# A change to a kernel

A Trainium2 kernel in raw Bass. Each change is traced through the code before it is run; then its result is given, and at the end why.

## The inputs

From the reference program:

~~~python
kernel_name = 'mk_seq_preln_d1_jaxref_r4_7d0c1f'
~~~

The reference program's inputs, by name, type and shape:

~~~text
L0_attn_dense: float32 [4, 1024, 256]
L0_attn_adj_rows: int32 [32768]
L0_attn_adj_cols: int32 [32768]
L0_attn_adj_vals: float32 [32768]
L0_attn_wq: float32 [256, 64]
L0_attn_wk: float32 [256, 64]
L0_attn_wv_w: float32 [256, 256]
L0_attn_wv_b: float32 [256]
L0_attn_qkv_w: float32 [256, 1536]
L0_attn_out_w: float32 [512, 256]
L0_attn_out_b: float32 [256]
L0_attn_conv_w: float32 [8, 1, 33, 1]
L0_ffn_Wr: float32 [8, 256]
L0_ffn_W1: float32 [8, 1024, 256]
L0_ffn_W2: float32 [8, 256, 1024]
L0_ffn_W3: float32 [8, 1024, 256]
~~~

## The kernel

This version passes the check below. Parts that the changes do not touch are left out, as marked.

~~~python
import numpy as np
import concourse.bass as bass
from concourse import mybir
from contextlib import ExitStack
F32 = mybir.dt.float32
F32R = mybir.dt.float32r
I32 = mybir.dt.int32
BF16 = mybir.dt.bfloat16
F16 = mybir.dt.float16
ACT = mybir.ActivationFunctionType
ALU = mybir.AluOpType
AX = mybir.AxisListType
P = 128
B, N, D = 4, 1024, 256
TOK = B * N
NT = TOK // P
NT0 = N // P
KD = D // P
H, DH, LM = 8, 64, 64
HP = H // 2
PER_LM = N // LM
# ... lines 22 to 24 left out
EDGES = 32768
EC = EDGES // P
# ... lines 27 to 32 left out
class Mine:
# ... lines 34 to 38 left out
    def did(self, instruction):
        self.n += 1
        return instruction.then_inc(self.semaphore, 1)
    def settle(self):
        self.engine.wait_ge(self.semaphore, self.n)
    def step(self, instruction):
        self.did(instruction)
        self.settle()
# ... lines 47 to 54 left out
        self.IDENT, self.PS = t["IDENT"], t["PS"]
# ... lines 56 to 59 left out
        self.IDXG, self.VP = sb("IDXG", [P, EC], I32), sb("VP", [P, EC])
        self.RHI, self.RLO = sb("RHI", [P, EC]), sb("RLO", [P, EC])
        self.e_in = sem("e_in")
        self.mine = t["chain_v"]
# ... lines 64 to 70 left out
        mine = self.mine.on(dve)
# ... lines 72 to 74 left out
        mine.step(dve.scalar_tensor_tensor(out=self.IDX2[:], in0=self.RMIN[:], scalar=float(N), in1=self.CMIN[:],
                                           op0=ALU.mult, op1=ALU.add))
# ... lines 77 to 94 left out
        mine = self.mine
# ... lines 96 to 104 left out
def attention(nc, t, dense, w, edges, edge_in, vs_at):
    X, XN, VAL, XT0, XG, PS = t["X"], t["XN"], t["VAL"], t["XT0"], t["XG"], t["PS"]
    IDENT = t["IDENT"]
    held = []
    with ExitStack() as ctx:
# ... lines 110 to 129 left out
        RSTD = sb("RSTD", [P, NT])
# ... lines 131 to 166 left out
        w_in = {k: sem("in_" + k) for k in ("wqk", "wt", "late")}
        chain_v, made = t["chain_v"], t["made"]
# ... lines 169 to 179 left out
        v_done, vs_ready, cv_done, rt_ready = sem("v_done"), sem("vs_ready"), sem("cv_done"), sem("rt_ready")
# ... lines 181 to 195 left out
        bank = lambda b: PS[:, b, :]
        two = lambda b: PS[:, b:b + 2, :].rearrange("p b n -> p (b n)")
        half = lambda h: slice(DH * (h % 2), DH * (h % 2) + DH)
        def sync(sp):
# ... lines 200 to 210 left out
            sp.dma_start(BAND[:], bass.AP(padded.tensor, 0, [[1, P], [padded.shape[1], H], [1, BAND_W]]))\
                .then_inc(w_in["late"], 16)
            sp.dma_start(WO[:], w["wo"].rearrange("(c p) n -> p c n", p=P)).then_inc(w_in["late"], 16)
            sp.dma_start(OB[:], w["ob"].partition_broadcast(P)).then_inc(w_in["late"], 16)
        def gpsimd(pool):
            pool.memset(IDENT[:], 0.0).then_inc(made, 1)
# ... lines 217 to 234 left out
            for g in range(8):
                pool.wait_ge(rstd_ready, g + 1)
                for m in range(0 if g >= 4 else 2, 4):
                    i, o = tile_no(g, m), 4 * g + m
                    pool.tensor_scalar(tile_of(XN, i), tile_of(X, i), MV[:, o, 0:1], RSTD[:, o:o + 1],
                                       ALU.subtract, ALU.mult).then_inc(xn_p, 1)
        def vector(dve):
# ... lines 242 to 266 left out
            def centred(u):
# ... lines 268 to 270 left out
                dve.tensor_scalar(XLR[:, u, :], bank(u)[:, 0:D], LMV[:, u, 0:1], None, ALU.subtract).then_inc(lm_ready, 1)
# ... lines 272 to 305 left out
            for h in range(2):
                rows = slice(DH * h, DH * h + DH)
                dve.tensor_copy(RECM[rows, :, h], R2[rows, 2, :]).then_inc(recm_ready, 1)
# ... lines 309 to 311 left out
            dve.tensor_reduce(PAIRMX[:, 0:1], R2[:, 0, :], AX.X, ALU.max).then_inc(pair_ready, 1)
            dve.wait_ge(fold_done, 3)
            dve.tensor_reduce(PAIRMX[0:LM, 1:2], bank(2)[0:LM, 0:2 * B * HP], AX.X, ALU.max).then_inc(pair_ready, 1)
# ... lines 315 to 338 left out
            dve.tensor_reduce(R3[:, 0, 0:1], two(4), AX.X, ALU.max, negate=True).then_inc(s3_max, 1)
# ... lines 340 to 355 left out
            def conv_out(i):
                dve.wait_ge(co_done, i + 1)
                dve.tensor_tensor(XG[:, i, :], bank(4 + i % 2)[:, 0:D], OB[:], ALU.add).then_inc(co_ready, 1)
# ... lines 359 to 362 left out
            for s in range(NSTEP):
# ... lines 364 to 367 left out
                elif ph == 1:
                    mine.settle()
                    dve.scalar_tensor_tensor(out=POLY[:], in0=product(1), scalar=0.25, in1=C4[:], op0=ALU.mult,
                                             op1=ALU.add).then_inc(pinv_v, 1)
# ... lines 372 to 377 left out
                if s in S3_AT:
                    c = S3_AT[s]
                    dve.wait_ge(s3_done, c + 1)
                    dve.tensor_reduce(R3[:, 0, c:c + 1], two(4), AX.X, ALU.max, negate=True).then_inc(s3_max, 1)
# ... lines 382 to 397 left out
                if s - 1 in CO_AT:
                    if s - 1 == min(CO_AT):
                        dve.wait_ge(w_in["late"], 48)
# ... lines 401 to 409 left out
        def scalar(act):
# ... lines 411 to 422 left out
            def normalise(g):
                act.wait_ge(rstd_ready, g + 1)
                for m in range(2):
                    i, o = tile_no(g, m), 4 * g + m
                    act.activation(tile_of(XN, i), tile_of(X, i), ACT.Identity, bias=NMR[:, o:o + 1],
                                   scale=RSTD[:, o:o + 1]).then_inc(xn_a, 1)
            def values(i):
                act.wait_ge(v_done, i + 1)
                act.activation(VS[:, i, :], bank(V_BANK[i]), ACT.Copy).then_inc(vs_ready, 1)
# ... lines 432 to 437 left out
            for c in range(HP):
                act.wait_ge(qk_done, c + 1)
                act.wait_ge(ql_ready, c + 1)
                act.activation(KL[:, c, :], bank((6, 7, 0, 1)[c])[:, B * LM:2 * B * LM], ACT.Copy,
                               scale=1.0 / PER_LM).then_inc(kl_ready, 1)
# ... lines 443 to 446 left out
            for i, dst in enumerate((MK, MQ)):
                act.wait_ge(fold_done, i + 1)
                for k in range(KD):
                    act.activation(dst[:, k, :].rearrange("p (c r j) -> p r c j", c=HP, r=2),
                                   PS[:, 4 + 2 * k:6 + 2 * k, 0:HP * LM].rearrange("p r (c j) -> p r c j", c=HP),
                                   ACT.Copy, scale=DH ** -0.5 if i else 1.0).then_inc(fold_ready, 1)
# ... lines 453 to 455 left out
            act.activation(P3[:, 0, :], two(4), ACT.Exp, bias=R3[:, 0, 0:1], accum_out=R3[:, 1, 0:1]).then_inc(s3_exp, 1)
            product = lambda b: bank(b)[:, 0:HP * LM].rearrange("p (c j) -> p c j", j=LM)
            for s in range(NSTEP):
                it, ph = divmod(s, 3)
                if ph == 2:
                    act.wait_ge(pinv_done, s + 1)
                    if it < ITERS - 1:
                        act.activation(Y[:], product(0), ACT.Copy).then_inc(pinv_a, 1)
                    act.activation(ZT[:], product(1), ACT.Copy).then_inc(pinv_a, 1)
# ... lines 465 to 475 left out
                if s in PT_AT:
                    c, h = PT_AT[s]
                    act.wait_ge(pt_done, 2 * c + h + 1)
                    act.activation(P3T[:, 4 * h:4 * h + 4, P * c:P * c + P],
                                   bank(6).rearrange("p (t n) -> p t n", n=P), ACT.Copy).then_inc(pt_ready, 1)
                if s in AT_AT:
                    i = AT_AT[s]
                    act.wait_ge(at_done, i + 1)
                    act.activation(AT[:, :, P * i:P * i + P], bank(7).rearrange("p (c n) -> p c n", n=P),
                                   ACT.Copy).then_inc(at_ready, 1)
# ... lines 486 to 489 left out
                if s in CV_AT:
                    c = CV_AT[s]
                    act.wait_ge(cv_done, c + 1)
                    for u in range(2):
                        act.activation(RT[:, c, 512 * u:512 * u + 512], bank(4 + u), ACT.Copy).then_inc(rt_ready, 1)
                if s == F_AT + 1:
                    act.wait_ge(dfg_done, 2)
                    act.wait_ge(r3_ready, 1)
                    for c in (2, 3):
                        act.activation(F[:, c, :], bank(2 + c // 2)[:, D * (c % 2):D * (c % 2) + D], ACT.Copy,
                                       scale=R3[:, 2, c:c + 1]).then_inc(f_ready, 1)
            act.wait_ge(dfg_done, 3)
            act.activation(G[:, 2:4, :].rearrange("p c d -> p (c d)"), bank(3), ACT.Copy).then_inc(g_ready, 1)
        def tensor(pe):
            mm = pe.matmul
# ... lines 505 to 527 left out
            def values(i):
# ... lines 529 to 599 left out
            mm(bank(2)[:, 2 * P:2 * P + 1], ONER[:], ALLMX[:, 3:4], start=True, stop=True).then_inc(fold_done, 1)
# ... lines 601 to 623 left out
            for s in range(NSTEP):
# ... lines 625 to 648 left out
                if s in S1_AT:
# ... lines 650 to 652 left out
                    for k in range(KD):
                        last = mm(bank(2 + i % 2), XT0[:, k, P * i:P * i + P], MQ[:, k, :],
                                  start=(k == 0), stop=(k == 1))
                    last.then_inc(s_done, 1)
                if s in PT_AT:
# ... lines 658 to 662 left out
                    for j in range(4):
                        n = 4 * h + j
                        last = pe.transpose(bank(6)[:, P * j:P * j + P], P3[:, c % 2, P * n:P * n + P], IDENT[:])
                    last.then_inc(pt_done, 1)
                if s in AT_AT:
# ... lines 668 to 672 left out
                    for c in range(HP):
                        last = pe.transpose(bank(7)[:, P * c:P * c + P], P1[:, i % 3, P * c:P * c + P], IDENT[:])
                    last.then_inc(at_done, 1)
                for i in V_AT.get(s, ()):
                    if i == 7:
                        pe.wait_ge(s_shift, NT0 + 2)
                    values(i)
                if s in CV_AT:
# ... lines 681 to 683 left out
                    else:
                        pe.wait_ge(vs_ready, NT0)
                        pe.wait_ge(s3_exp, HP)
                        pe.wait_ge(w_in["late"], 48)
                    for n in range(NT0):
                        last = band(c, n)
                    last.then_inc(cv_done, 1)
                for c in D_AT.get(s, ()):
                    pe.wait_ge(pt_ready, 2 * HP)
                    for n in range(NT0):
                        for h in (2 * c, 2 * c + 1):
                            last = part(bank(6)[half(h), LM * c:LM * c + LM], VS[:, n, DH * h:DH * h + DH],
                                        P3T[:, n, LM * h:LM * h + LM], start=(n == 0), stop=(n == NT0 - 1))
                    if c == HP - 1:
                        last.then_inc(dfg_done, 1)
                if s == TURN_AT:
                    edges.turn(pe, 2)
                if s == F_AT:
                    pe.wait_ge(df_ready, 1)
                    pe.wait_ge(edges.edge_ready, 1)
                    for h in range(H):
                        c = h // 2
                        last = mm(bank(2 + c // 2)[half(h), (c % 2) * D:(c % 2) * D + D], DT[half(h), c, :],
# ... lines 707 to 714 left out
            for h in range(H):
                c = h // 2
                last = mm(bank(2 + c // 2)[half(h), (c % 2) * D:(c % 2) * D + D], ZT[half(h), c, :],
# ... lines 718 to 722 left out
            pe.wait_ge(co_ready, NT0)
            pe.wait_ge(at_ready, NT0)
        def out_product(pe, i, read):
            if i >= 4:
                pe.wait_ge(read, i - 3)
            for c in range(HP):
                last = pe.matmul(PS[:, 4 + i % 4, 0:D], AT[:, c, P * i:P * i + P], G[:, c, :],
                                 start=(c == 0), stop=(c == HP - 1))
# ... lines 731 to 744 stand in the diff
def adjacency(nc, t, wq, wk, wvw, wvb, scores, wpack, edges, at, late):
    X, XN, VAL, XT0, XG, PS = t["X"], t["XN"], t["VAL"], t["XT0"], t["XG"], t["PS"]
    IDENT, AL, NAL, WSH, WSL, RAW = t["IDENT"], t["AL"], t["NAL"], t["WSH"], t["WSL"], t["RAW"]
    held = []
    def sem(name):
        held.append(nc.alloc_semaphore(name))
        return held[-1]
    IOTA, SEL, ZERO = late("IOTA", [P, R32]), late("SEL", [P, 4, NT0]), late("ZERO", [P, R32])
    NODE = late("NODE", [P, NT0])
    MNODE = late("MNODE", [P, NT0])
    AS, AP_, RED = late("AS", [P, R32]), late("AP_", [P, NT0]), late("RED", [P, 6])
    GOT = late("GOT", [P, NG, GC])
# ... lines 757 to 772 stand in the diff
    SC = at("SC", [P, 16, 512], ring0)
    wqk_in, wv_in = sem("inb_wqk"), sem("inb_wv")
    chain_v, chain_a, made = t["chain_v"], t["chain_a"], t["made"]
    o_done, xg_ready = sem("o_done"), sem("xg_ready")
    enc_ready, et_done, et_ready = sem("enc_ready"), sem("et_done"), sem("et_ready")
    q_done, q_ready, k_ready = sem("q_done"), sem("q_ready"), sem("k_ready")
    n_done, first_part, parts_ready, part_v = sem("n_done"), sem("first_part"), sem("parts_ready"), sem("part_v")
    sc_done, sc_a, sc_v, sc_out = sem("sc_done"), sem("sc_a"), sem("sc_v"), sem("sc_out")
# ... lines 781 to 790 left out
    bank = lambda b: PS[:, b, :]
    two = lambda b: PS[:, b:b + 2, :].rearrange("p b n -> p (b n)")
    UNITS = [(i, 0) for i in range(4)] + [(i, 1) for i in range(4)] + [(i, n) for i in range(4, NT0) for n in range(2)]
    score_bank = lambda u: (6, 7, 0, 1)[u % 4]
    k_bank, q_bank = (lambda b: (6, 1)[b % 2]), (lambda b: (7, 3)[b % 2])
    table = scores.rearrange("n (m o) -> (n m) o", o=1)
    of_act = lambda i: i % 16 in ON_ACT
    act_hots = lambda i: sum(of_act(n) for n in range(i + 1))
    slot = lambda i: i % RINGH
    EARLY = 5
    HIGH_AFTER = {16 * (RAW_AFTER + 1) + 4 * c + 5: c for c in range(EARLY)}
    ORDER = []
    for b in range(NHB):
# ... lines 804 to 810 stand in the diff
        dve.tensor_tensor(WSL[:, c, :], RAW[:, CW * c:CW * c + CW], WSH[:, c, :].bitcast(F32), ALU.subtract)\
            .then_inc(wl_first, 1)
    def sync(sp, values_used):
        sp.wait_ge(values_used, 2)
        for i in range(4):
            sp.dma_start(WQK[:, :, DH * i:DH * i + DH], (wq, wk)[i // 2].rearrange("(k p) n -> p k n", p=P))\
                .then_inc(wqk_in, 16)
# ... lines 818 to 820 left out
        def spread(b):
            if b >= 2:
                sp.wait_ge(hot_used, 16 * (b - 1))
            tiles = slice(GT + HB * b, GT + HB * b + HB)
            for i, src in enumerate((edges.col16, edges.row16)):
                sp.dma_start(BC[:, b % 2, i, :], src[tiles, :].rearrange("t p -> (t p)").partition_broadcast(P))\
                    .then_inc(bc_in[b % 2], 16)
        sp.wait_ge(edges.h16_out, 32)
        spread(0)
        spread(1)
        for u, (i, n) in enumerate(UNITS):
            sp.wait_ge((sc_a, sc_v)[u % 2], u // 2 + 1)
            sp.dma_start(scores[P * i:P * i + P, 512 * n:512 * n + 512], SC[:, u, :]).then_inc(sc_out, 16)
        for b in range(2, NHB):
            spread(b)
            if b == RAW_AFTER:
                sp.wait_ge(val_ready, 16)
                sp.dma_start(RAW[:], wpack[0:P, :]).then_inc(raw_in, 16)
    def gpsimd(pool, constants):
# ... lines 840 to 842 left out
        pool.iota(NODE[:], pattern=[[P, NT0]], base=0, channel_multiplier=1,
                  allow_small_or_imprecise_dtypes=True).then_inc(made, 1)
        pool.iota(MNODE[:], pattern=[[-P, NT0]], base=0, channel_multiplier=-1,
# ... lines 846 to 848 left out
        for q in range(4):
            pool.affine_select(out=SEL[:], in_=SEL[:], compare_op=ALU.not_equal, fill=1.0, base=-R32 * q,
                               pattern=[[-1, 4], [-4, NT0]], channel_multiplier=1).then_inc(made, 1)
            pool.wait_ge(made, 18 + q)
        pool.wait_ge(edges.edge_ready, 1)
        constants(pool)
        pool.wait_ge(sc_out, 16 * len(UNITS))
        for g in range(NG):
            if g >= NG // 2:
                pool.wait_ge(oh_ready, ORDER.index(("got", g - NG // 2)) + 1)
            for j in range(GC):
                pool.indirect_dma_start(GOT[:, g, j:j + 1], None, table,
                                        bass.IndirectOffsetOnAxis(ap=edges.IDXG[:, GC * g + j:GC * g + j + 1], axis=0))\
# ... lines 862 to 865 left out
        pool.partition_all_reduce(RED[:, 4:5], RED[:, 3:4], P, bass.bass_isa.ReduceOp.add).then_inc(allsum, 1)
    def vector(dve):
        mine = chain_v.on(dve)
        for i in range(NT0):
            dve.wait_ge(o_done, i + 1)
            dve.tensor_tensor(XG[:, i, :], XG[:, i, :], bank(4 + i % 4)[:, 0:D], ALU.add).then_inc(xg_ready, 1)
            if i % 2:
# ... lines 873 to 878 stand in the diff
            dve.scalar_tensor_tensor(out=QS[DH:P, cols], in0=bank(2 + 2 * n)[DH:P, :], scalar=DH ** -0.5,
                                     in1=QS[DH:P, cols].bitcast(F32), op0=ALU.mult, op1=ALU.subtract).then_inc(k_ready, 1)
# ... lines 881 to 896 stand in the diff
            dve.wait_ge(val_done, q + 1)
            dve.tensor_tensor(tiles_of(VAL, 2 * q, 2), bank(4 + q % 2).rearrange("p (t d) -> p t d", t=2),
                              bcast(WVB[:].unsqueeze(1), [P, 2, D]), ALU.add).then_inc(val_ready, 1)
            if q >= 4:
                dve.wait_ge(xt_done, q - 3)
                dve.tensor_tensor(tiles_of(XN, 2 * q, 2), tiles_of(XN, 2 * q, 2),
                                  XG[:, 2 * (q % 4):2 * (q % 4) + 2, :], ALU.add).then_inc(enc_ready, 1)
        def hot(i):
# ... lines 905 to 907 left out
            if i == 0:
                dve.wait_ge(sc_out, 16 * len(UNITS))
            if i >= RINGH:
                dve.wait_ge(hot_used, i + 1 - RINGH)
            dve.tensor_scalar(HOT[:, slot(i), :], BC[:, b % 2, n // 8, :], NODE[:, n % 8:n % 8 + 1], None,
                              ALU.is_equal).then_inc(hot_v, 1)
        def row_parts(group, tile, count):
            if group >= 2:
                dve.wait_ge(oh_used, group - 1)
            u, cs, shape = group % 2, slice(tile, tile + count), [P, count, R32]
            mine.did(dve.tensor_tensor(OHL[:, u, 0:count], bcast(edges.RLO[:, cs].unsqueeze(2), shape),
# ... lines 919 to 932 stand in the diff
                              bank(q_bank(b)), ALU.mult).then_inc(dot_read, 1)
            dve.wait_ge(dot_read, b + 1)
            dve.tensor_reduce(DOT[:, b % 2, :], PROD[:], AX.X, ALU.add).then_inc(dot_ready, 1)
            dve.wait_ge(dot_ready, b + 1)
        def gathered(g, group):
            dve.wait_ge(got[g % (NG // 2)], 16 * GC * (1 + g // (NG // 2)))
            weigh(group, GOT[:, g, :], GC * g, GC)
        dve.wait_ge(made, 16)
        group = 0
        for b in range(NHB):
            for n in range(16):
# ... lines 944 to 946 left out
                if i in (2, 5):
                    value_step(i // 5)
                if i - LAG in STEP_AFTER:
                    value_step(STEP_AFTER[i - LAG])
                if i == LATE_SUM:
                    mine.step(dve.scalar_tensor_tensor(out=X[:, 0:B, :], in0=XN[:, 0:B, :], scalar=2.0,
                                                       in1=X[:, 0:B, :], op0=ALU.mult, op1=ALU.add))
# ... lines 954 to 960 stand in the diff
                gathered(GROUP_AFTER[b], group)
# ... lines 962 to 968 stand in the diff
            gathered(g, group)
            group += 1
        weight_low(dve, 0)
        dve.wait_ge(a_done, 1)
        dve.tensor_copy(AS[:], bank(0)[:, 0:R32]).then_inc(as_ready, 1)
        dve.wait_ge(al_done, 1)
        mine.step(dve.tensor_copy(AP_[:], bank(1)[:, 0:NT0]))
        dve.tensor_reduce(RED[:, 0:1], AP_[:], AX.X, ALU.max).then_inc(mx_ready, 1)
# ... lines 977 to 984 left out
    def scalar(act):
        chain_a.on(act)
        for q in range(4):
            act.wait_ge(et_done, q + 1)
            act.activation(E0T[:, :, 256 * q:256 * q + 256], bank(q % 2).rearrange("p (k n) -> p k n", k=KD),
                           ACT.Copy).then_inc(et_ready, 1)
            if q % 2:
                n = q // 2
                for i, (dst, scale) in enumerate(((QS, DH ** -0.5), (KH, 1.0))):
                    act.wait_ge(q_done, 2 * n + i + 1)
                    act.activation(dst[:, 512 * n:512 * n + 512], bank(2 + 2 * n + i), ACT.Copy, scale=scale)\
                        .then_inc(q_ready, 1)
        for u in range(0, len(UNITS), 2):
# ... lines 998 to 1004 stand in the diff
            if i == ON_ACT[0]:
                act.wait_ge(sc_out, 16 * len(UNITS))
            if i >= RINGH:
                act.wait_ge(hot_used, i + 1 - RINGH)
            chain_a.did(act.activation(HOT[:, slot(i), :], BC[:, b % 2, n // 8, :], ACT.Abs,
                                       bias=MNODE[:, n % 8:n % 8 + 1]))
            chain_a.settle()
            act.activation(HOT[:, slot(i), :], HOT[:, slot(i), :], ACT.Relu, bias=1.0, scale=-1.0).then_inc(hot_a, 1)
        def xt_copy(q):
# ... lines 1014 to 1016 left out
            act.activation(XTV[:, q % 2], bank(2).rearrange("p (k n) -> p k n", k=KD), ACT.Copy).then_inc(xt_ready, 1)
        def weight_high(c):
            act.activation(WSH[:, c, :], RAW[:, CW * c:CW * c + CW], ACT.Copy).then_inc(wh_ready, 1)
        act.wait_ge(made, 16)
        for i in range(16 * NHB):
            if of_act(i):
                hot(i)
            if i in STEP_AFTER and 4 <= STEP_AFTER[i] + 1 < 16:
                xt_copy(STEP_AFTER[i] + 1)
# ... lines 1026 to 1030 left out
        act.wait_ge(hot_used, 16 * NHB)
# ... lines 1032 to 1035 left out
    def tensor(pe, out_product):
        mm = pe.matmul
        def part(*a, **k):
            return pe.matmul(*a, skip_group_check=True, **k)
        def enc_turn(q):
# ... lines 1041 to 1043 left out
            for k in range(KD):
                for j in range(2):
                    last = pe.transpose(bank(q % 2)[:, (2 * k + j) * P:(2 * k + j + 1) * P],
                                        tile_of(XN, 2 * q + j)[:, k * P:k * P + P], IDENT[:])
            last.then_inc(et_done, 1)
        def project(n):
            pe.wait_ge(et_ready, 2 * n + 2)
            for i in range(2):
                for k in range(KD):
                    last = mm(bank(2 + 2 * n + i), WQK[:, k, P * i:P * i + P], E0T[:, k, 512 * n:512 * n + 512],
                              start=(k == 0), stop=(k == 1))
                last.then_inc(q_done, 1)
        for i in range(NT0):
# ... lines 1057 to 1059 left out
        def score(u):
            i, n = UNITS[u]
            if u >= 4:
                pe.wait_ge((sc_a, sc_v)[u % 2], u // 2 - 1)
            rows, cols = slice(P * i, P * i + P), slice(512 * n, 512 * n + 512)
            mm(bank(score_bank(u)), QS[:, rows], KH[:, cols], start=True, stop=False)
            mm(bank(score_bank(u)), QS[0:DH, rows], KLO[:, cols], start=False, stop=True).then_inc(sc_done, 1)
# ... lines 1067 to 1069 left out
        pe.wait_ge(xg_ready, NT0)
        pe.wait_ge(k_ready, 2)
        score(0)
        score(1)
        project(1)
        pe.wait_ge(et_ready, 4)
        score(2)
        score(3)
# ... lines 1078 to 1083 stand in the diff
                          WQK[:, k, DH:3 * DH], start=(k == 0), stop=(k == 1))
        last.then_inc(n_done, 1)
        pe.wait_ge(wv_in, 32)
        def turn_step(q):
            if q >= 5:
                pe.wait_ge(xt_ready, q - 4)
            else:
                pe.wait_ge(part_v, 1)
            for k in range(KD):
                for j in range(2):
                    last = pe.transpose(bank(2)[:, (2 * k + j) * P:(2 * k + j + 1) * P],
                                        tile_of(XN, 2 * q + j)[:, k * P:k * P + P], IDENT[:])
            last.then_inc(xt_done, 1)
        def value_step(q):
# ... lines 1098 to 1101 left out
            for j in range(2):
                for k in range(KD):
# ... lines 1104 to 1107 left out
                    last = mm(bank(4 + q % 2)[:, D * j:D * j + D], left, WVW[:, k, :], start=(k == 0), stop=(k == 1))
            last.then_inc(val_done, 1)
        def one_hot_products(i):
            b, n = divmod(i, 16)
            if of_act(i):
                pe.wait_ge(hot_a, act_hots(i))
            else:
                pe.wait_ge(hot_v, i + 1 - act_hots(i))
            if n == 0 and b >= 2:
                pe.wait_ge(dot_read, b - 1)
# ... lines 1118 to 1128 stand in the diff
            pe.wait_ge(oh_ready, group + 1)
            for j in range(count):
                last = part(sums(j % 4), OHH[:, group % 2, j, :], OHL[:, group % 2, j, :], start=False, stop=False)
            last.then_inc(oh_used, 1)
        value_step(0)
        value_step(1)
        pe.wait_ge(sc_a, len(UNITS) // 2)
        pe.wait_ge(sc_v, len(UNITS) // 2)
# ... lines 1137 to 1143 stand in the diff
                i = 16 * b + n
                if i in STEP_AFTER:
                    value_step(STEP_AFTER[i])
                    if 4 <= STEP_AFTER[i] + 1 < 16:
                        turn_step(STEP_AFTER[i] + 1)
                one_hot_products(i)
                if n == (9 if b == NHB - 1 else 13) and b:
                    row_sums(group, HB)
                    group += 1
                if n == 3 and b - 1 in GROUP_AFTER:
                    row_sums(group, GC)
                    group += 1
        if NHB - 1 in GROUP_AFTER:
            row_sums(group, GC)
            group += 1
        row_sums(group, HB)
        for g in range(NLEFT, NG):
            group += 1
            row_sums(group, GC)
# ... lines 1163 to 1167 left out
        for q in range(4):
            last = mm(bank(1)[R32 * q:R32 * q + R32, 0:NT0], AS[:], SEL[:, q, :], start=True, stop=True)
        last.then_inc(al_done, 1)
        for _ in range(56):
            part(bank(3)[:, 0:P], IDENT[:], IDENT[:], start=True, stop=True)
# ... lines 1173 to 1185 left out
def program(nc, dense, wqk, wqt, wkt, wv, wo, ob, convp, rows, cols, vals, wq, wk, wvw, wvb, wrt, wpack, out):
    scores = nc.dram_tensor("scores", (N, N), F32, kind="Internal").ap()
    row16 = nc.dram_tensor("row16", (EC, P), F16, kind="Internal").ap()
    col16 = nc.dram_tensor("col16", (EC, P), F16, kind="Internal").ap()
# ... lines 1190 to 1192 left out
    with ExitStack() as whole:
        def sb(name, shape, dt=F32, ctx=whole):
            return ctx.enter_context(nc.sbuf_tensor(name, shape, dt))
        def at(name, shape, offset, dt=F32):
            return nc.alloc_sbuf_tensor_at(name, shape, dt, offset=offset)
        top = [229344]
        def high(name, shape, dt=F32):
            top[0] -= -(-int(np.prod(shape[1:])) * (2 if dt in (BF16, F16) else 4) // 32) * 32
            return at(name, shape, top[0], dt)
        t = {
            "base": -(-nc.sbuf_base // 32) * 32,
            "X": sb("X", [P, NT, D]), "XN": sb("XN", [P, NT, D]), "VAL": sb("VAL", [P, NT, D]),
            "IDENT": sb("IDENT", [P, P]), "AL": sb("AL", [P, NT0]), "NAL": sb("NAL", [P, NT0]),
            "WSH": at("WSH", [P, NCH, CW], FBASE, F32R), "WSL": at("WSL", [P, NCH, CW], FBASE + 24576, F32R),
            "RAW": at("RAW", [P, NCH * CW], FBASE + 49152),
            "PS": whole.enter_context(nc.psum_tensor("PS", [P, 8, 512], F32)),
# ... lines 1209 to 1212 left out
            return held[-1]
        t["chain_v"], t["chain_a"], t["made"] = Mine(sem("vchain")), Mine(sem("achain")), sem("made")
        with ExitStack() as first:
            t["XT0"] = sb("XT0", [P, KD, N], ctx=first)
            t["XG"] = sb("XG", [P, NT0, D], ctx=first)
            edges = Edges(high, sem, t, row16, col16)
            second, held_b, weight_low, wl_first, al_ready = adjacency(
                nc, t, wq, wk, wvw, wvb, scores, wpack, edges, at, high)
            begin, held_a, out_product, values_used = attention(
                nc, t, dense, {"wqk": wqk, "wqt": wqt, "wkt": wkt, "wv": wv, "wo": wo, "ob": ob, "convp": convp},
                edges, (rows, cols, vals), top[0] + 8192)
            third, constants, held_c = ffn(nc, t, wrt, wpack, xh_rows, acc, slots, out, at, edges, weight_low, wl_first, al_ready)
            with nc.Block() as block:
                @block.sync
                def _(sp):
                    begin[0](sp)
                    second[0](sp, values_used)
                    third[0](sp)
                @block.gpsimd
                def _(pool):
                    begin[1](pool)
# ... lines 1234 to 1251 left out
def ffn(nc, t, wrt, wpack, xh_rows, acc, slots, out, at, edges, first_low, wl_first, al_ready):
    X, XN, VAL, PS = t["X"], t["XN"], t["VAL"], t["PS"]
    IDENT, AL, NAL, WSH, WSL = t["IDENT"], t["AL"], t["NAL"], t["WSH"], t["WSL"]
    XBASE = t["base"]
    held = []
    with ExitStack() as ctx:
        place = [FBASE + 49152]
        early = [229344]
        def sb(name, shape, dt=F32):
            size = 4 * int(np.prod(shape[1:]))
            place[0] += -(-size // 32) * 32
            return at(name, shape, place[0] - (-(-size // 32) * 32), dt)
        def const(name, shape, dt=F32):
            early[0] -= -(-4 * int(np.prod(shape[1:])) // 32) * 32
            return at(name, shape, early[0], dt)
# ... lines 1267 to 1275 left out
        XTH = at("XTH", [P, 2, KD, TS], place[0] - 8192, F32R)
        XTL = at("XTL", [P, 2, KD, TS], place[0] - 4096, F32R)
        SG = sb("SG", [P, NB, D])
        XHH = [at(f"XHH{j}", [P, KD, 512], XBASE + ROW + 4096 * j, F32R) for j in range(NGRP)]
        XHL = [at(f"XHL{j}", [P, KD, 512], XBASE + 2 * ROW + 4096 * j, F32R) for j in range(NGRP)]
        WB = [a[:].rearrange("p t d -> p (t d)")[:, 0:NCH * CW] for a in (XN, VAL)]
        AC = X[:, 0:4, :].rearrange("p (u s) d -> p u s d", u=2)
        OUTR = X[:, 4:8, :].rearrange("p (u s) d -> p u s d", u=2)
# ... lines 1284 to 1286 left out
        RSTD = sb("RSTD2", [P, NT])
# ... lines 1288 to 1305 left out
        TEX = sb("TEX", [1, NRT], I32)
# ... lines 1307 to 1318 left out
        chain_v, chain_a, made = t["chain_v"], t["chain_a"], t["made"]
# ... lines 1320 to 1334 left out
        bank = lambda b: PS[:, b, :]
        two = lambda b: PS[:, b:b + 2, :].rearrange("p b n -> p (b n)")
        wide = lambda n: 512 if n < SH else TS
        def sync(sp):
# ... lines 1339 to 1343 left out
            def store_acc(g):
                sp.wait_ge(y_read, g + 1)
                sp.dma_start(av[g], X[:, NB * g:NB * g + NB, :]).then_inc(acc_out, 16)
# ... lines 1347 to 1355 left out
            sp.wait_ge(edges.edge_ready, 1)
# ... lines 1357 to 1443 left out
        def scalar(act):
            def sigmoid2(j):
# ... lines 1446 to 1448 left out
                act.activation(SG[:], SG[:], ACT.Square, bias=HALF[:, 0:1], scale=0.5).then_inc(sig_ready, 1)
# ... lines 1450 to 1452 left out
            def normalise(j):
                act.wait_ge(rstd_ready, j + 1)
                for b in range(NB):
                    i = NB * j + b
                    act.activation(M[:, j % 2, b, :], X[:, i, :], ACT.Identity, bias=NMR[:, i:i + 1],
                                   scale=RSTD[:, i:i + 1]).then_inc(xn_ready, 1)
            def group_high(j):
                act.wait_ge(gt_done, j + 1)
                act.activation(XHH[j][:].rearrange("p k n -> p (k n)"), two(6), ACT.Copy).then_inc(xhh_ready, 1)
# ... lines 1462 to 1470 left out
            def high(n):
# ... lines 1472 to 1474 left out
                act.activation(HH[:, n % RING, 0:wide(n)], HF[:, n % 2, 0:wide(n)], ACT.Copy).then_inc(hh_ready, 1)
            def weight_high(n):
# ... lines 1477 to 1481 left out
                act.activation(WSH[:, c, :], WB[tile % 2][:, CW * c:CW * c + CW], ACT.Copy).then_inc(wh_ready, 1)
# ... lines 1483 to 1497 left out
            for k in range(KD):
                act.activation(XHH[0][:, k, :], bank(6 + k), ACT.Copy).then_inc(xhh_ready, 1)
# ... lines 1500 to 1526 left out
        def vector(dve):
# ... lines 1528 to 1535 left out
            def weigh(j):
                dve.wait_ge(sig_ready, j + 2)
                dve.tensor_tensor(M[:, j % 2], M[:, j % 2], SG[:], ALU.mult).then_inc(m_ready, 1)
# ... lines 1539 to 1544 left out
            def moments(j):
# ... lines 1546 to 1552 left out
                dve.tensor_scalar(STD[:, gs], MV[:, gs, 1], EPS, None, ALU.add).then_inc(var_ready, 1)
# ... lines 1554 to 1564 left out
            def logits(j):
# ... lines 1566 to 1571 left out
                dve.tensor_tensor(LD[:, gs], LG[:, gs, 0], LMX[:, gs], ALU.subtract).then_inc(lg_ready, 1)
# ... lines 1573 to 1620 left out
            def addresses():
# ... lines 1622 to 1628 left out
                dve.scalar_tensor_tensor(out=SI[:, 3, :], in0=SI[:, 2, :], scalar=float(NSUB), in1=SI[:, 1, :],
                                         op0=ALU.mult, op1=ALU.add).then_inc(addr_ready, 1)
# ... lines 1631 to 1636 left out
            def low(n):
                dve.wait_ge(hh_ready, n + 1)
                dve.tensor_tensor(HL[:, n % RING, 0:wide(n)], HF[:, n % 2, 0:wide(n)],
                                  HH[:, n % RING, 0:wide(n)].bitcast(F32), ALU.subtract).then_inc(hl_ready, 1)
            def weight_low(n):
                r, c = n - SH, n % NCH
                dve.wait_ge(wh_ready, r + 1)
                dve.tensor_tensor(WSL[:, c, :], WB[r // NCH % 2][:, CW * c:CW * c + CW], WSH[:, c, :].bitcast(F32),
                                  ALU.subtract).then_inc(wl_ready, 1)
            def rows_low(tile):
                dve.wait_ge(xth_ready, tile + 1)
                dve.tensor_tensor(XTL[:, tile % 2], bank(6 + tile % 2).rearrange("p (k n) -> p k n", k=KD),
                                  XTH[:, tile % 2].bitcast(F32), ALU.subtract).then_inc(xtl_ready, 1)
# ... lines 1650 to 1669 left out
            dve.tensor_tensor(WR2[:, :, E_:2 * E_], WR[:], WR2[:, :, 0:E_].bitcast(F32), ALU.subtract).then_inc(wr_split, 1)
# ... lines 1671 to 1695 left out
            for n in range(SH):
# ... lines 1697 to 1727 left out
                if n == 55:
                    dve.wait_ge(tb_in, 16)
                    dve.tensor_scalar(TG[:], TB[:].bitcast(I32)[:, :, 0], TOK - 1, None, ALU.min).then_inc(tg_ready, 1)
# ... lines 1731 to 1747 left out
        def tensor(pe):
            def mm(*a, **k):
                return pe.matmul(*a, skip_group_check=True, **k)
# ... lines 1751 to 1879 left out
~~~

## The check

Each version is built for the chip and then run in the instruction-level simulator with its race detector on. The run must end, and the outputs must be finite and agree with the reference within bounds. A version can fail by a data race, a semaphore race, a deadlock, NaN or inf, wrong values, a read of memory that it has not written, or a refusal by the build. The simulator fills memory that was never written with NaN and refuses most reads of bytes that still belong to an earlier tile.

## Change 1, to the kernel above

~~~diff
--- before.py
+++ after.py
@@ -731,14 +731,14 @@
             return last
     return (sync, gpsimd, vector, scalar, tensor), held, out_product, dfg_done
 GC = 16
-GT = 160
+GT = 128
 NG = GT // GC
 HB = 8
 NHB = (EC - GT) // HB
 RINGH = 16
-GROUP_AFTER = {2: 0, 3: 1, 4: 2, 5: 3, 7: 4, 8: 5, 9: 6, 10: 7, 11: 8}
+GROUP_AFTER = {1: 0, 3: 1, 5: 2, 7: 3, 9: 4, 11: 5, 13: 6}
 LAG = 10
-RAW_AFTER = 7
+RAW_AFTER = 9
 NLEFT = len(GROUP_AFTER)
 ON_ACT = (3, 7, 11, 15)
 R32 = 32
@@ -757,16 +757,17 @@
     DOT = late("DOT", [P, 2, HB])
     WQK = late("WQK2", [P, KD, 4 * DH])
     BC = late("BC16", [P, 2, 2, HB * P], F16)
-    PCS = late("PCS", [P, NT0, 3, 2 * DH], BF16)
+    PCS = late("PCS", [P, NT0, 2, 2 * DH], F16)
+    MAXES, EXPO = late("MAXES", [P, 3]), late("EXPO", [1, 8], I32)
+    ONE, RC = late("ONE", [1, P]), late("RC", [P, 3])
     PROD = WQK[:].rearrange("p k n -> p (k n)").rearrange("p (t d) -> p t d", t=HB)
     OHH, OHL = late("OHH", [P, 2, GC, R32]), late("OHL", [P, 2, GC, R32])
     ring0 = FBASE + 16384
-    HOT = at("HOT", [P, RINGH, HB * P], ring0, BF16)
+    HOT = at("HOT", [P, RINGH, HB * P], ring0, F16)
     raw0 = FBASE + 49152
     E0T = at("E0T", [P, KD, N], raw0)
     QS, KH = at("QS", [P, N], raw0 + 8192, F32R), at("KH", [P, N], raw0 + 12288, F32R)
     KLO = at("KLO", [DH, N], raw0 + 16384, F32R)
-    REST = at("REST", [P, NT0, 2 * DH], raw0 + 16384)
     WVW = at("WVW", [P, KD, D], raw0 + 20480)
     WVB = at("WVB", [P, D], raw0 + 22528)
     XTV = at("XTV", [P, 2, KD, 2 * P], raw0)
@@ -804,7 +805,7 @@
         ORDER += [("dot", b - 1)] * (b > 0) + [("got", GROUP_AFTER.get(b))] * (b in GROUP_AFTER)
     ORDER += [("dot", NHB - 1)] + [("got", g) for g in range(NLEFT, NG)]
     LATE_SUM = 16 * (RAW_AFTER + 1)
-    STEP_AFTER = {5 * q + 4: q + 2 for q in range(14)}
+    STEP_AFTER = {10 * q + 4: q + 2 for q in range(14)}
     def weight_low(dve, c):
         dve.wait_ge(wh_ready, c + 1)
         dve.wait_ge(hot_used, 16 * NHB)
@@ -873,6 +874,9 @@
                 dve.wait_ge(xg_ready, i + 1)
                 dve.tensor_tensor(tiles_of(XN, i - 1, 2), tiles_of(XN, i - 1, 2), XG[:, i - 1:i + 1, :],
                                   ALU.add).then_inc(enc_ready, 1)
+        dve.memset(ONE[:], 1.0)
+        def largest(n):
+            mine.did(dve.tensor_reduce(MAXES[:, n:n + 1], two(2 + 2 * n), AX.X, ALU.max, apply_absolute_value=True))
         for n in range(2):
             cols = slice(512 * n, 512 * n + 512)
             dve.wait_ge(q_ready, 2 * n + 1)
@@ -881,16 +885,36 @@
             dve.wait_ge(q_ready, 2 * n + 2)
             dve.tensor_tensor(KLO[:, cols], bank(3 + 2 * n)[0:DH, :], KH[0:DH, cols].bitcast(F32), ALU.subtract)\
                 .then_inc(k_ready, 1)
-        for u in range(1, len(UNITS), 2):
+            if n == 0:
+                largest(0)
+        def score_out(u):
             dve.wait_ge(sc_done, u + 1)
             dve.tensor_copy(SC[:, u, :], bank(score_bank(u))).then_inc(sc_v, 1)
+        for u in (1, 3, 5):
+            score_out(u)
+        largest(1)
+        mine.settle()
+        dve.tensor_tensor(MAXES[:, 2:3], MAXES[:, 0:1], MAXES[:, 1:2], ALU.max).then_inc(k_ready, 1)
+        for u in (7, 9):
+            score_out(u)
+        dve.wait_ge(q_done, 5)
+        mine.step(dve.tensor_reduce(EXPO[:, 0:1].bitcast(F32), bank(4)[0:1, 0:P], AX.X, ALU.max))
+        mine.step(dve.tensor_scalar(EXPO[:, 1:2], EXPO[:, 0:1], 23, None, ALU.logical_shift_right))
+        mine.step(dve.tensor_scalar(EXPO[:, 2:3].bitcast(F32), EXPO[:, 1:2], 20.0, 240.0, ALU.max, ALU.min))
+        mine.did(dve.tensor_scalar(EXPO[:, 3:4], EXPO[:, 2:3].bitcast(F32), -1.0, 268.0, ALU.mult, ALU.add))
+        mine.did(dve.tensor_scalar(EXPO[:, 4:5], EXPO[:, 2:3].bitcast(F32), -14.0, None, ALU.add))
+        mine.did(dve.tensor_scalar(EXPO[:, 5:6], EXPO[:, 2:3].bitcast(F32), -17.0, None, ALU.add))
+        mine.settle()
+        dve.tensor_scalar(EXPO[:, 3:6], EXPO[:, 3:6], 23, None, ALU.logical_shift_left).then_inc(k_ready, 1)
+        for u in (11, 13):
+            score_out(u)
+        dve.wait_ge(q_done, 6)
+        dve.tensor_copy(RC[:], bank(5)[:, 0:3]).then_inc(parts_ready, 1)
+        score_out(15)
         dve.wait_ge(first_part, 1)
-        dve.tensor_tensor(REST[:], two(2).rearrange("p (t d) -> p t d", t=NT0), PCS[:, :, 0, :], ALU.subtract)\
-            .then_inc(part_v, 1)
-        dve.wait_ge(part_v, 1)
-        mine.step(dve.tensor_copy(PCS[:, :, 1, :], REST[:]))
-        mine.step(dve.tensor_tensor(REST[:], REST[:], PCS[:, :, 1, :], ALU.subtract))
-        dve.tensor_copy(PCS[:, :, 2, :], REST[:]).then_inc(parts_ready, 1)
+        dve.wait_ge(parts_ready, 1)
+        dve.scalar_tensor_tensor(out=PCS[:, :, 1, :], in0=two(2).rearrange("p (t d) -> p t d", t=NT0), scalar=RC[:, 0:1],
+                                 in1=PCS[:, :, 0, :], op0=ALU.mult, op1=ALU.subtract).then_inc(part_v, 1)
         def value_step(q):
             if q == 0:
                 dve.wait_ge(wv_in, 32)
@@ -919,14 +943,18 @@
                                        bcast(IOTA[:].unsqueeze(1), shape), ALU.is_equal))
             mine.step(dve.tensor_tensor(OHH[:, u, 0:count], bcast(edges.RHI[:, cs].unsqueeze(2), shape),
                                         bcast(IOTA[:].unsqueeze(1), shape), ALU.is_equal))
-        def weigh(group, values, tile, count):
+        def weigh(group, values, tile, count, scaled=False):
             shape = [P, count, R32]
-            mine.step(dve.tensor_tensor(values, values, edges.VP[:, tile:tile + count], ALU.mult))
+            if scaled:
+                mine.step(dve.scalar_tensor_tensor(out=values, in0=values, scalar=RC[:, 2:3],
+                                                   in1=edges.VP[:, tile:tile + count], op0=ALU.mult, op1=ALU.mult))
+            else:
+                mine.step(dve.tensor_tensor(values, values, edges.VP[:, tile:tile + count], ALU.mult))
             dve.tensor_tensor(OHH[:, group % 2, 0:count], OHH[:, group % 2, 0:count], bcast(values.unsqueeze(2), shape),
                               ALU.mult).then_inc(oh_ready, 1)
         def dots(b):
             dve.wait_ge(hot_used, 16 * (b + 1))
-            mine.did(dve.tensor_scalar(PROD[:].rearrange("p t d -> p (t d)"), bank(k_bank(b)), DH ** -0.5, None,
+            mine.did(dve.tensor_scalar(PROD[:].rearrange("p t d -> p (t d)"), bank(k_bank(b)), RC[:, 1:2], None,
                                        ALU.mult))
             mine.settle()
             dve.tensor_tensor(PROD[:].rearrange("p t d -> p (t d)"), PROD[:].rearrange("p t d -> p (t d)"),
@@ -954,7 +982,7 @@
                 if n == 11 and b:
                     row_parts(group, GT + HB * (b - 1), HB)
                     dots(b - 1)
-                    weigh(group, DOT[:, (b - 1) % 2, :], GT + HB * (b - 1), HB)
+                    weigh(group, DOT[:, (b - 1) % 2, :], GT + HB * (b - 1), HB, True)
                     group += 1
             if b in GROUP_AFTER:
                 row_parts(group, GC * GROUP_AFTER[b], GC)
@@ -962,7 +990,7 @@
                 group += 1
         row_parts(group, EC - HB, HB)
         dots(NHB - 1)
-        weigh(group, DOT[:, (NHB - 1) % 2, :], EC - HB, HB)
+        weigh(group, DOT[:, (NHB - 1) % 2, :], EC - HB, HB, True)
         group += 1
         for g in range(NLEFT, NG):
             row_parts(group, GC * g, GC)
@@ -998,7 +1026,9 @@
             act.wait_ge(sc_done, u + 1)
             act.activation(SC[:, u, :], bank(score_bank(u)), ACT.Copy).then_inc(sc_a, 1)
         act.wait_ge(n_done, 1)
-        act.activation(PCS[:, :, 0, :], two(2).rearrange("p (t d) -> p t d", t=NT0), ACT.Copy).then_inc(first_part, 1)
+        act.wait_ge(parts_ready, 1)
+        act.activation(PCS[:, :, 0, :], two(2).rearrange("p (t d) -> p t d", t=NT0), ACT.Copy, scale=RC[:, 0:1])\
+            .then_inc(first_part, 1)
         def hot(i):
             b, n = divmod(i, 16)
             act.wait_ge(bc_in[b % 2], 32 * (b // 2 + 1))
@@ -1078,6 +1108,12 @@
         pe.wait_ge(k_ready, 4)
         for u in range(4, len(UNITS)):
             score(u)
+            if u == 9:
+                pe.wait_ge(k_ready, 5)
+                mm(bank(4)[0:1, 0:P], MAXES[:, 2:3], IDENT[:], start=True, stop=True).then_inc(q_done, 1)
+            if u == 13:
+                pe.wait_ge(k_ready, 6)
+                mm(bank(5)[:, 0:3], ONE[:], EXPO[:, 3:6].bitcast(F32), start=True, stop=True).then_inc(q_done, 1)
         for i in range(NT0):
             for k in range(KD):
                 last = mm(bank(2 + i // 4)[:, 2 * DH * (i % 4):2 * DH * (i % 4) + 2 * DH], E0T[:, k, P * i:P * i + P],
@@ -1118,11 +1154,11 @@
             q = n // 8
             out = bank((k_bank, q_bank)[q](b))
             for tile in range(HB):
-                for piece in range(3):
+                for piece in range(2):
                     last = part(out[:, DH * tile:DH * tile + DH], HOT[:, slot(i), P * tile:P * tile + P],
                                 PCS[:, n % 8, piece, DH * (1 - q):DH * (1 - q) + DH],
                                 start=(n % 8 == 0 and tile == 0 and piece == 0),
-                                stop=(n % 8 == 7 and piece == 2))
+                                stop=(n % 8 == 7 and piece == 1))
             last.then_inc(hot_used, 1)
         sums = lambda q: bank(0)[R32 * q:R32 * q + R32, 0:R32]
         def row_sums(group, count):
@@ -1137,7 +1173,7 @@
         pe.wait_ge(made, 16)
         for q in range(4):
             part(sums(q), ZERO[:], ZERO[:], start=True, stop=False)
-        pe.wait_ge(parts_ready, 1)
+        pe.wait_ge(part_v, 1)
         group = 0
         for b in range(NHB):
             for n in range(16):
~~~

### Trace

1. Inventory, in diff order.
- GT 160→128, GROUP_AFTER, RAW_AFTER: NG 10→8, NHB 12→16, NLEFT 7, GOT shrinks.
- Late tensors: PCS becomes `[P, NT0, 2, 2*DH]` F16. MAXES, EXPO, ONE and RC are new. HOT becomes F16, and REST goes.
- STEP_AFTER keys become 4, 14, …, 134.
- Vector: ONE memset, `largest`, the EXPO chain, RC from bank 5, and PCS piece 1 with `part_v`.
- `weigh` gains `scaled`; `dots` uses RC[:,1:2]; two callers pass True.
- Scalar: waits `parts_ready`, scales by RC[:,0:1].
- Tensor: two small matmuls into banks 4 and 5 with `q_done`; two pieces instead of three; wait on `part_v`.

2. Loop constants. NHB is 16, so i runs 0..255. The last value step is at PE i=134 and vector i=144, before LATE_SUM=160. SP issues spread(9), then waits `val_ready` 16 (vector i=144, which is b=9 and needs only spread(9)), then loads RAW. spread(10) is first needed at i=160. HIGH_AFTER starts at 165. No cycle appears.

3. Group order. Vector takes dots(b-1) at n=11 and a gather group at the end of b=1,3,…,13. PE takes gathers at n=3 of b+1 and dots at n=13 (n=9 when b=15). Both sides give dot0, got0, dot1, dot2, got1, …, dot14, dot15, got7. At b=15 the vector engine reaches n=11 with i=251, needing `hot_used` 236; PE has completed 240 or more before it blocks. Pool's reuse wait for g=4 looks up ("got", 0), present in ORDER. The order agrees.

4. Does the score interleave deadlock? DVE emits u=1,3,5, then k_ready 5, then u=7,9, then waits q_done 5. PE at u=9 needs sc_v 3, supplied by u=5. It then needs k_ready 5, already emitted, and raises q_done from 4 to 5. PE u=11 and 13 need sc_v 4 and 5, supplied by u=7 and 9. After u=13, k_ready 6 follows the EXPO chain without any later score. q_done 6 lets RC be written, and u=15 needs sc_v 6 from u=11. ACT's even units only follow `sc_done`. It runs through.

5. Banks 2 to 5. `largest(0)` reads banks 2,3 after `q_ready` 2, when ACT has read both; `largest(1)` reads 4,5 after `q_ready` 4. PE overwrites bank 4 only after k_ready 5, which follows `mine.settle()`. It writes bank 5 after k_ready 6. The token products into banks 2,3 come later still. `value_step(0)` writes bank 4 in program order after them; DVE read bank 4 before k_ready 6. No collision is found.

6. ONE: `dve.memset(ONE[:], 1.0)` has no increment. PE reads ONE after k_ready 6, raised by a much later DVE instruction; the Trainium skill describes VectorE's queue as strict FIFO, and many settled DVE instructions lie between. A low suspicion remains, not a finding.

7. Scaling. With biased exponent e, column 3 holds 268-e, so s=2^(141-e) and s·max < 2^15, inside F16. Column 4 gives 2^(e-141)=1/s, and column 5 gives 2^(e-144)=1/(8s). A product of two s-scaled banks times 1/s times 1/(8s) is the dot over 8, which equals DH^-0.5. Two F16 pieces keep about 22 bits. The one-hot is 0 or 1 in F16. The arithmetic holds.

8. Waits round PCS: ACT waits `parts_ready` 1, DVE waits `first_part` 1 and its own `parts_ready`, PE waits `part_v` 1. `turn_step` also waits `part_v`, now raised by the last reader of banks 2,3. Closed.

9. Placement. `high` allocates downward, and attention receives `top[0] + 8192` as `vs_at`. The last late tensors are OHH and OHL, 2·16·32·4 = 4096 bytes each, so +8192 is the first byte above them. Which tensor lies there, and how far does it reach? VS's declaration is left out, but `vs_at` names it, and `act.activation(VS[:, i, :], bank(V_BANK[i]), ...)` copies a whole 512-wide bank for NT0=8 tiles. At four bytes that is 8·512·4 = 16384.

10. Old bytes above OHH: PCS 6144 + BC 8192 + WQK 2048 = 16384. VS covered exactly these three, all written after attention is done with VS (the SP waits `values_used` 2 before loading WQK, for instance). The exact fit supports four-byte VS.

11. New bytes above OHH: RC 32 + ONE 512 + EXPO 32 + MAXES 32 + PCS 4096 + BC 8192 + WQK 2048 = 14944. VS now runs 16384-14944 = 1440 bytes further. Going upward: DOT 64, GOT 512, RED 32, AP_ 32, AS 128, total 768; MNODE 32, NODE 32, ZERO 128, SEL 128, IOTA 128, total 1216. The remaining 224 bytes enter the Edges tensors, whose last printed one is RLO (about 56 columns). The constant 8192 was not changed.

12. Who writes these during attention? Pool's adjacency part follows its attention part, whose last printed work is the XN normalisation. It then runs `pool.iota(NODE[:], ...)`, the MNODE iota and the SEL selects; the only printed waits there are on `made`, and lines 840-842 are left out. ACT writes VS[:, 7, :], bytes 14336..16383, which holds the whole overlap, in `values(7)` much later; PE reads VS for the band and the `part` products. Nothing printed orders Pool's iota and SEL writes against ACT's write of tile 7: Pool's `xn_p` increments precede the iotas, and a later wait on them says nothing about the iotas. Edges' fields must also survive attention to `row_parts` and would meet the same VS tail.

13. If some hidden order existed, VS would erase constants or edge rows, or they would erase VS; values would then be wrong. With the printed order it is an unordered write pair.

14. Other operands: the F16 matmul pairs F16 with F16; the small matmuls use F32 with partitions starting at 0; RC is a [P,1] F32 scalar. These appear legal.

15. Forecast: the handshakes and scaling hold, but shrinking PCS moves VS over live late constants. The first expected failure is a data race between Pool's constant writes and attention's VS tile 7. The residual doubt is the unseen declaration of VS; wrong values come second.

Verdict before the run: it fails with a data race (chance of passing: 17 in 100).

### Result

The version failed with a data race.

~~~text
RaceCondition: Single-core race (core 0)
WRITE(VS_91) without proper synchronization with prior op WRITE(IOTA_63) which is Pool instruction #42, but this WRITE is only synchronized with Pool instructions through #17.
Prior Instruction I-758 :  PL Iota out=[dt.float32@IOTA_63_set:[[32, 128], [1, 32]]] pattern=[[1, 32]] base=0 channel_multiplier=0  update:S[made]++1
Current Instruction I-5242 : ACT Activation wait:S[v_done]>=8 out=[dt.float32@VS_91_set+3584:[[4096, 128], [1, 512]]] in=[dt.float32@PS_set+1024:[[4096, 128], [1, 512]], 0, 1, 0] func=ActivationFunctionType.Copy  update:S[vs_ready]++1
~~~

## Trying a fix

Steps 9 to 12 found this. The message's current write is ACT's copy of VS tile 7 (+3584, row 4096 float32); the prior is Pool's IOTA, instruction 42 against synchronisation through 17. Lowering `vs_at` by step 11's 1440 bytes ends VS at WQK's top.

~~~diff
--- before.py
+++ after.py
@@ -1257,5 +1257,5 @@
             begin, held_a, out_product, values_used = attention(
                 nc, t, dense, {"wqk": wqk, "wqt": wqt, "wkt": wkt, "wv": wv, "wo": wo, "ob": ob, "convp": convp},
-                edges, (rows, cols, vals), top[0] + 8192)
+                edges, (rows, cols, vals), top[0] + 6752)
             third, constants, held_c = ffn(nc, t, wrt, wpack, xh_rows, acc, slots, out, at, edges, weight_low, wl_first, al_ready)
             with nc.Block() as block:
~~~

Because `top[0]` rose by 1568 bytes, VS still starts 128 bytes above its old start, so it meets no attention tensor below that it missed before. It now covers 1440 bytes of OHH, which `row_parts` first writes long after attention's last VS reads, behind `o_done` and `sc_out`. The offset stays a multiple of 32. Doubt remains over the unincremented ONE memset, left-out placements in the last phase, and the F16 scaling, none of which the stopped run tested. Chance of passing: 78 in 100.

The patched version failed with a data race.

~~~text
PsumBankConflict: PSUM bank conflict (core 0): PE WRITE(PS) and the earlier DVE READ(PS) both use PSUM bank 5, partitions 0-31, and nothing orders them: the earlier instruction is DVE instruction #246 and engine PE is only synchronized with DVE instructions through #244. Two engines may not access one 2048-byte PSUM bank within the same 32-partition quadrant at the same time, reads included and whether or not their bytes overlap (here partitions 0-127 on DVE and 0-127 on PE): the bank is one single-ported RAM per partition and the hardware does not arbitrate. On trn2 the NEFF runs to completion and NRT reports TRAINIUM_NC_ERROR_TYPE_PSUM_COLLISION (NRT_EXEC_COMPLETED_WITH_ERR, code 1004), a colliding read can return corrupted data and a colliding Activation or DVE write is mostly dropped; measured for every pairing of a PE write, an Activation read or write and a DVE read or write in one block, clean across quadrants and across banks. Order the two with a semaphore wait, or put them on different banks. (neuron-cc's scheduler fences such pairs, in a pass concourse does not run; Tile s
~~~

### A second try, on top of the first

The first fault is gone: the message no longer names VS or IOTA, and a second fault that it hid now shows. The earlier access is DVE instruction 246, a read of bank 5, which fits the new `dve.tensor_copy(RC[:], bank(5)[:, 0:3])`. PE's last sure wait is in `score(15)`, `sc_v` at least 6, supplied by u=11. DVE then issues u=13 and the RC copy: u=11 is 244, u=13 is 245, RC is 246, so PE knows DVE through 244. `value_step(1)` writes bank 5 before PE's later `sc_v` and `part_v` waits. Step 5 checked only the bank 4 read there. PE must know the copy complete before `value_step(1)`; the copy's own increment, `parts_ready` 1, shows that. `value_step(0)` uses bank 4, whose EXPO read `k_ready` 6 already covers, and banks 2 and 3 are next written by PE after `part_v`.

~~~diff
--- before.py
+++ after.py
@@ -1168,4 +1168,5 @@
             last.then_inc(oh_used, 1)
         value_step(0)
+        pe.wait_ge(parts_ready, 1)
         value_step(1)
         pe.wait_ge(sc_a, len(UNITS) // 2)
~~~

The wait orders PE's bank 5 write after the RC copy's completion. It cannot close a cycle: the copy needs only `q_done` 6 and the scores of u=11 and u=13, all issued by PE earlier, and `parts_ready` rises once. The count of no semaphore changes. Remaining doubt lies in what has not yet run: the one-hot phase with 16 blocks, placements in the last phase and the F16 accuracy. Chance of passing: 77 in 100.

The patched version passed the check.

The last run passed, so the race on `VS` and the conflict on bank 5 are both cured; the patched version was not run on a chip. The wait comes between the two value steps, where PE's next write to bank 5 after the `RC` copy needs it. `VS` now shares 1440 bytes with `OHH` at different times. The offset 6752 is still a literal that must be recounted when a tensor from `OHL` up to `WQK` changes size. The run raised no complaint about the unincremented `ONE` memset.

## Why change 1 failed

`VS` reaches 16384 bytes up from a fixed offset. Overlapping writes of two engines need a wait between them, as the first message says. Before the change none was needed against the late constants: `PCS`, `BC` and `WQK` filled the span exactly, and `VS` ended where `DOT` begins. The repair restores that end.

The second rule, from the second message, is that two engines may not use one PSUM bank in one quadrant unordered, reads included. Before the change the last DVE read of bank 5 ahead of the value steps was that of `KLO`, covered by PE's wait for `k_ready` 4. The copy into `RC` came with the change and raises `parts_ready`, for which PE did not wait before `value_step(1)` wrote the bank. The message cuts off before it names the instructions; the code names them, and the wait placed there bears this out.

A chip could be harmed by both. The Trainium skill's architecture page has engines run independently except through semaphores, so whichever write to the shared bytes is last destroys the other's data. On the bank, a colliding read can return corrupted data.

The trace in hindsight. Steps 9 to 12 decided the first fault, through the sums 14944, 1440, 1216 and 224. Step 3 has one false number: i=251 is one of the `ON_ACT` one-hots, so the vector engine does not need `hot_used` 236 there; its `hot_used` wait at n=11 is the one in `dots(14)`, which needs 240, and the conclusion stands.

Step 5 missed the second fault. Its "No collision is found" tests `value_step(0)` on bank 4 and leaves out `value_step(1)` on bank 5. For the same reason the words in step 15 that the handshakes hold are false for bank 5.

Step 9 inferred the size of `VS` from the printed copy, its declaration being left out; the message confirms float32 rows of 4096 elements. Step 12 argued from the printed `NODE`, `MNODE` and `SEL` writes; the message names the `IOTA` write, whose line is not printed, and confirms the missing order.

To carry over. When tensors in a downward-growing region change size, recompute the span of any tensor placed there by a fixed offset, and check that each newly covered tensor is ordered against it on every engine. When a change adds an access to a PSUM bank, reads included, check that the accesses of other engines to that bank, before it and after it, are ordered with it.
